# A change to a kernel

A Trainium2 kernel in raw Bass. Each change is traced through the code before it is run; then its result is given, and at the end why.

## The inputs

The reference program's inputs, by name, type and shape:

~~~text
x: float32 [2, 512, 128]
ctx_1024: float32 [2, 32, 128]
mask_BxSxS2_bf0: bool [2, 512, 32]
mask_BxS2_bf0: bool [2, 32]
mask_Bx1xSxS2_if1: int32 [2, 1, 512, 32]
L0_attn_qkv_w: float32 [384, 128]
L0_attn_qkv_b: float32 [384]
L0_attn_proj_w: float32 [128, 128]
L0_attn_proj_b: float32 [128]
L0_xattn_Wq: float32 [128, 128]
L0_xattn_bq: float32 [128]
L0_xattn_Wk: float32 [128, 128]
L0_xattn_bk: float32 [128]
L0_xattn_Wv: float32 [128, 128]
L0_xattn_bv: float32 [128]
L0_xattn_Wo: float32 [128, 128]
L0_xattn_bo: float32 [128]
L0_ffn_w1: float32 [512, 128]
L0_ffn_b1: float32 [512]
L0_ffn_w2: float32 [128, 512]
L0_ffn_b2: float32 [128]
L1_attn_Wq: float32 [128, 128]
L1_attn_Wk: float32 [128, 128]
L1_attn_Wv: float32 [128, 128]
L1_attn_Wo: float32 [128, 128]
L1_attn_bo: float32 [128]
L1_xattn_Wv: float32 [128, 128]
L1_xattn_Wk: float32 [128, 128]
L1_xattn_Wq: float32 [128, 128]
L1_xattn_Wo: float32 [128, 128]
L1_xattn_bo: float32 [128]
L1_ffn_W1: float32 [512, 128]
L1_ffn_b1: float32 [512]
L1_ffn_W2: float32 [128, 512]
L1_ffn_b2: float32 [128]
~~~

## The kernel

This version passes the check below. Parts that the changes do not touch are left out, as marked.

~~~python
from contextlib import ExitStack
import numpy as np
import concourse.bass as bass
from concourse import mybir
from concourse.alu_op_type import AluOpType as ALU
F32 = mybir.dt.float32
BF16 = mybir.dt.bfloat16
U8 = mybir.dt.uint8
I32 = mybir.dt.int32
ACT = mybir.ActivationFunctionType
AX = mybir.AxisListType
RMAX = bass.bass_isa.ReduceOp.max
RADD = bass.bass_isa.ReduceOp.add
B, S, D, H, S2, F = 2, 512, 128, 16, 32, 512
HD = D // H
P = 128
NT = B * S // P
TB = S // P
T = B * S
FC = F // P
SCALE = 1.0 / float(np.sqrt(HD))
ATTN = {0: 0, 1: 1, 3: 2, 4: 3}
TILED = {0: 0, 1: 1, 4: 2}
OUT_W = {0: "proj", 1: "xo0", 3: "ao", 4: "xo1"}
LAG = 4
ROUND = 1.5 * 2.0 ** 23
NEG = -1e30
W_AT = {}
_c = 0
for _n, _w in (("qkv", 384), ("proj", D), ("xq0", D), ("xk0", D), ("xv0", D), ("xo0", D), ("aq", D), ("ak", D),
               ("av", D), ("ao", D), ("xq1", D), ("xk1", D), ("xv1", D), ("xo1", D)):
    W_AT[_n] = (_c, _c + _w)
    _c += _w
W_COLS = _c
C_AT = {"bq": 0, "bk": 1, "xbq": 2, "xbk": 3, "b1": 4}
C_COLS = 4 + FC
R_AT = {}
_c = 0
for _n, _w in (("qkv_b", 384), ("xbv", D), ("res0", D), ("res1", D), ("res2", D), ("res3", D), ("res4", D), ("res5", D), ("g_b1", F)):
    R_AT[_n] = (_c, _c + _w)
    _c += _w
R_COLS = _c
K_AT = {}
_c = 0
for _n, _w in (("ident", P), ("headblk", P), ("head16", H), ("pairmask", 2), ("causal", P), ("causalT", P),
               ("blkK", H * S2), ("blkV", 4 * (D + H)), ("rep", H * S2)):
    K_AT[_n] = (_c, _c + _w)
    _c += _w
K_COLS = _c
K_FIRST = K_AT["causal"][0]
QKV_W = 3 * D
def constants():
    k = np.zeros((P, K_COLS), np.float32)
    p = np.arange(P)
    def put(name, a):
        k[:, K_AT[name][0]:K_AT[name][1]] = a.reshape(P, -1)
    put("ident", np.eye(P))
    put("headblk", (p[:, None] // HD == p[None, :] // HD))
    put("head16", (p[:, None] // HD == np.arange(H)[None, :]))
    put("pairmask", (p[:, None] // HD % 2 == np.arange(2)[None, :])
        & ((p[:, None] < 16 * PRODUCTS) | ((p[:, None] // 16 == PRODUCTS) & (p[:, None] % HD < 3))))
    put("causal", np.where(p[None, :] > p[:, None], NEG, 0.0))
    put("causalT", np.where(p[:, None] > p[None, :], NEG, 0.0))
    hk = np.arange(H * S2)
    put("blkK", (p[:, None] // HD == hk[None, :] // S2))
    v = np.zeros((P, 4, D + H))
    for j in range(4):
        v[:, j, :D] = (p[None, :] // HD == 4 * j + p[:, None] // S2)
        v[:, j, D:] = (np.arange(H)[None, :] == 4 * j + p[:, None] // S2)
    put("blkV", v)
    put("rep", np.where(p[:, None] < S2, p[:, None] == hk[None, :] % S2, 0.0))
    return k
PRODUCTS = 6
K_STACKS = ((0, 3), (3, 2), (5, 1))
K_READS = len(K_STACKS)
PAIRS = H // 2
ROWS1 = 16 * PRODUCTS
ROWS2 = ROWS1 + 16
COL1 = {3: 0, 2: 512, 0: 896, 1: 1024}
COL2 = {0: 0, 1: 512, 3: 896, 2: 1024}
HEADW = 1280
NH = B * H
QUAD = 4
EW = 32
LEAD = 5
def build(nc, x, xT, wT, cols, rows, consts, ctxT, w1, w2, g1, g2, m0, m1, out):
    ctx = ExitStack()
    with ctx:
        def sb(name, shape, dt=F32):
            return ctx.enter_context(nc.sbuf_tensor(name, shape, dt))
        names = {}
        def sem(name):
            if name not in names:
                names[name] = ctx.enter_context(nc.semaphore(name))
            return names[name]
        ps = ctx.enter_context(nc.psum_tensor("ps", [P, 8, 512], F32))
        bounceQ = nc.dram_tensor("bounceQ", (B, PRODUCTS * P, S), BF16, kind="Internal").ap()
        bounceK = nc.dram_tensor("bounceK", (B, 3 * P, S), BF16, kind="Internal").ap()
        def bank(n):
            return ps[:, n, :]
        W = sb("W", [P, W_COLS])
        C = sb("C", [P, C_COLS])
        R = sb("R", [P, R_COLS])
        K = sb("K", [P, K_COLS])
        XTQ = sb("XTQ", [P, 3 * T])
        XT = [XTQ[:, i * T:(i + 1) * T] for i in range(2)]
        QT = XTQ[:, 2 * T:3 * T]
        PE_ = XTQ[:, 0:2 * HEADW].rearrange("p (a n) -> p a n", a=2)
        X = [sb(f"X{i}", [P, NT, D]) for i in range(2)]
        XB = sb("XB", [P, NT, D])
        RES = sb("RES", [P, NT, D])
        rest = RES[:, :, :].rearrange("p (a t) d -> p a (t d)", a=2)
        stats = sb("stats", [P, NT, 6])
        mv = sb("mv", [P, NT, 2])
        rstd = sb("rstd", [P, NT])
        half = sb("half", [P, NT])
        varp = sb("varp", [P, NT])
        nmean = sb("nmean", [P, NT])
        nbias = sb("nbias", [P, NT])
        ATT = sb("ATT", [P, NT, D])
        ATTT = sb("ATTT", [P, T])
        identB = sb("identB", [P, P], BF16)
        causalB = sb("causalB", [P, P], BF16)
        causalTB = sb("causalTB", [P, P], BF16)
        repB = sb("repB", [S2, H * S2], BF16)
        eps1 = sb("eps1", [P, 1])
        HH = sb("HH", [P, FC * T])
        QKV = HH[:, 0:NT * 3 * D].rearrange("p (t c) -> p t c", t=NT)
        KS = HH[:, :].bitcast(BF16).rearrange("p (h n) -> p h n", h=PAIRS)
        scratch = sb("scratch", [P, 3 * T])
        KT, QE, KE = (scratch[:, i * T:(i + 1) * T] for i in range(3))
        SS = scratch[:, 0:T].rearrange("p (a h k) -> p a h k", a=2, h=H)
        PP = scratch[:, T:2 * T].rearrange("p (a n) -> p a n", a=2)
        PT = scratch[:, 2 * T:3 * T].rearrange("p (a n) -> p a n", a=2)
        parts = scratch[:, :].bitcast(BF16).rearrange("p (a c n) -> p a c n", a=2, c=3)
        QC, KC = parts[:, 0], parts[:, 1]
        KUall = [sb(f"KU{u}", [P, PAIRS * T], BF16) for u in range(2)]
        KU = [a[:, :].rearrange("p (h n) -> p h n", h=PAIRS) for a in KUall]
        HQ = KUall[0][:, 0:FC * T]
        XQ = KUall[0][:, 4 * T:5 * T]
        XQT = KUall[0][:, 5 * T:6 * T]
        xqf = KUall[0][:, 6 * T:8 * T].bitcast(F32)
        WNAMES = ("w1n", "w2n", "g1n", "g2n")
        WN = {n: KUall[1][:, 2 * F * i:2 * F * (i + 1)].bitcast(F32) for i, n in enumerate(WNAMES)}
        WQ = {n: KUall[1][:, F * (8 + i):F * (9 + i)] for i, n in enumerate(WNAMES)}
# ... lines 146 to 159 left out
        CT = sb("CT", [P, B * S2])
        CR = sb("CR", [P, B, 4, S2])
        xk = sb("xk", [P, 2, B * S2])
        KB = sb("KB", [P, 2, B, H, S2])
        VB = sb("VB", [P, 2, B, 4, D + H])
# ... lines 165 to 171 left out
        MB = sb("MB", [S2, 2, T], BF16)
# ... lines 173 to 175 left out
        VA = sb("VA", [P, NT, H, EW])
        QS = sb("QS", [P, PAIRS, T], BF16)
        negm = sb("negm", [P, NT, H])
        nrest = sb("nrest", [P, TB, QUAD])
        NS = sb("NS", [P, NT, H, HD], BF16)
        OT = sb("OT", [P, S])
        rz = sb("rz", [P, 2, TB, QUAD])
        WQT = {n: sb(n + "t", [P, F], BF16) for n in WN}
# ... lines 184 to 190 left out
        HQT = sb("HQT", [P, 2, F], BF16)
# ... lines 192 to 199 left out
        def w(name):
            return W[:, W_AT[name][0]:W_AT[name][1]]
        def row(name):
            return R[:, R_AT[name][0]:R_AT[name][1]]
        def k(name):
            return K[:, K_AT[name][0]:K_AT[name][1]]
        def tile(t, n=P):
            return slice(t * n, (t + 1) * n)
        def batch(b):
            return slice(b * TB, (b + 1) * TB)
        def heads(a):
            return a.unsqueeze(2).to_broadcast([P, a.shape[1], HD])
        def split(a, n):
            return a.rearrange("p (a b) -> p a b", b=n)
        block = ctx.enter_context(nc.Block())
        @block.sync
        def _(sp):
# ... lines 217 to 228 left out
            for n, a in (("w1n", w1), ("w2n", w2), ("g1n", g1), ("g2n", g2)):
                src = a.rearrange("(j p) d -> p j d", p=P) if a.shape[0] == F else a
                dst = split(WN[n][:, :], D) if a.shape[0] == F else WN[n][:, :]
                sp.dma_start(dst, src).then_inc(sem(n + "_loaded"), 16)
            sp.wait_ge(sem("ks_ones"), 1)
            for b in range(B):
                sl = slice(b * S, (b + 1) * S)
                first = 0
                for part, signal in enumerate(("q_high", "q_middle", "q_split")):
                    sp.wait_ge(sem(signal), b + 1)
                    times = 3 - part
# ... lines 240 to 258 left out
        def _(pool):
            chain = [0]
            def step(ins):
                chain[0] += 1
                ins.then_inc(sem("pool_step"), 1)
                pool.wait_ge(sem("pool_step"), chain[0])
# ... lines 265 to 270 left out
            pool.wait_ge(sem("consts0_loaded"), 16)
            nc.gpsimd.tensor_copy(identB[:, :], k("ident")).then_inc(sem("identB_ready"), 1)
            pool.wait_ge(sem("ctx_loaded"), 16)
            for b in range(B):
                last = nc.gpsimd.tensor_copy(CR[:, b, :, :], CT[:, tile(b, S2)].unsqueeze(1).to_broadcast([P, 4, S2]))
            last.then_inc(sem("ctxrep_ready"), 1)
            pool.wait_ge(sem("consts_loaded"), 16)
            nc.gpsimd.tensor_copy(causalB[:, :], k("causal"))
            nc.gpsimd.tensor_copy(causalTB[:, :], k("causalT")).then_inc(sem("causal_ready"), 1)
            nc.gpsimd.tensor_copy(repB[:, :], k("rep")[0:S2, :]).then_inc(sem("rep_ready"), 1)
# ... lines 281 to 313 left out
            def integers(n, g, scales, ternary):
                for j in range(scales):
                    sl = slice(j * F // scales, (j + 1) * F // scales)
                    last = nc.gpsimd.tensor_scalar(wtmp[:, sl], WN[g][:, sl], winv[:, n + j:n + j + 1], ROUND, ALU.mult, ALU.add)
                step(last)
                if ternary:
                    step(nc.gpsimd.tensor_scalar(wtmp[:, :], wtmp[:, :], ROUND + 1.0, ROUND - 1.0, ALU.min, ALU.max))
                nc.gpsimd.tensor_scalar(WQ[g][:, :], wtmp[:, :], ROUND, None, ALU.subtract).then_inc(sem(g + "_quantised"), 1)
                pool.wait_ge(sem(g + "_quantised"), 1)
# ... lines 323 to 326 left out
            for n, g, scales in ((0, "w1n", FC), (FC, "w2n", 1)):
                pool.wait_ge(sem(g + "_scaled"), 1)
                integers(n, g, scales, False)
            ln_pool(0)
            pool.wait_ge(sem("g1n_scaled"), 1)
            integers(5, "g1n", 1, True)
            pool.wait_ge(sem("g2n_scaled"), 1)
            integers(6, "g2n", 1, True)
            ln_pool(1)
            pool.wait_ge(sem("xmax_ready"), 1)
# ... lines 337 to 342 left out
        def _(act):
            def ln_apply(l):
                act.wait_ge(sem("ln_rstd"), B * l + 1)
                for t in range(TB):
                    last = nc.scalar.activation(X[(l + 1) % 2][:, t, :], RES[:, t, :], ACT.Identity,
                                                bias=nbias[:, t:t + 1], scale=rstd[:, t:t + 1])
                last.then_inc(sem("ln_applied0"), 1)
            def weights_copy(first):
                for n in (first, first + 1):
                    act.wait_ge(sem("wT_psum"), n + 1)
                    nc.scalar.copy(WQT[WNAMES[n]][:, :], bank(n).bitcast(BF16)[:, 0:F]).then_inc(sem("wT_ready"), 1)
            def xt_copy(l, b):
                act.wait_ge(sem("xT_psum"), B * (l - 1) + b + 1)
                nc.scalar.copy(XT[l % 2][:, b * S:(b + 1) * S], bank(4 + b)).then_inc(sem("xT_ready"), 1)
            def att_copy(l, b):
                act.wait_ge(sem("attT_psum"), B * ATTN[l] + b + 1)
                nc.scalar.copy(ATTT[:, b * S:(b + 1) * S], bank(4 + b)).then_inc(sem("attT_ready"), 1)
            def cross(l, n):
                for b in range(B):
                    xt_copy(l, b)
                    act.wait_ge(sem("xq_psum"), B * n + b + 1)
                    nc.scalar.activation(QT[:, b * S:(b + 1) * S], bank(4 + b), ACT.Identity,
                                         bias=C[:, 2:3] if n == 0 else 0.0).then_inc(sem("xq_ready"), 1)
                for t in range(NT):
                    act.wait_ge(sem("xs_shifted"), NT * n + t + 1)
# ... lines 368 to 392 left out
            for n in range(2):
                act.wait_ge(sem("xk_psum"), 2)
                nc.scalar.activation(xk[:, n, :], ps[:, 7, n * 64:n * 64 + 64], ACT.Identity,
                                     bias=C[:, 3:4] if n == 0 else 0.0).then_inc(sem("xk_ready"), 1)
            act.wait_ge(sem("eps_set"), 1)
            for b in range(B):
# ... lines 399 to 417 left out
            for b in range(B):
                sl = slice(b * S, (b + 1) * S)
                xt_copy(3, b)
                for n, (name, C3) in enumerate((("q", QC), ("k", KC))):
                    act.wait_ge(sem(f"a{name}_psum"), b + 1)
                    nc.scalar.copy(C3[:, 0, sl], bank(2 * n + b)).then_inc(sem(f"{name}_high"), 1)
                for n, (name, C3) in enumerate((("q", QC), ("k", KC))):
                    act.wait_ge(sem(f"{name}_rest"), b + 1)
                    nc.scalar.copy(C3[:, 1, sl], rest[:, n, :]).then_inc(sem(f"{name}_middle"), 1)
            for n in range(LEAD - 1, NH + LEAD + 1):
                c = n - LEAD
                g = (c + 1) // QUAD
                if (c + 1) % QUAD == 0 and g < NH // QUAD:
                    act.wait_ge(sem("negm_psum"), g + 1)
                    r = g * QUAD % H // 2
# ... lines 433 to 436 left out
                if 0 <= c < NH:
# ... lines 438 to 440 left out
                    nc.scalar.activation(PE_[:, c % 2, :], ps[:, 3:6, :].rearrange("p a b -> p (a b)")[:, 0:HEADW],
                                         ACT.Exp, scale=SCALE).then_inc(sem("aexp_ready"), 1)
                if c >= QUAD and c % QUAD == 0:
                    g = c // QUAD - 1
                    act.wait_ge(sem("pv_done"), c)
# ... lines 446 to 467 left out
        def _(dve):
            chain = [0]
            def step(ins):
                chain[0] += 1
                ins.then_inc(sem("dve_step"), 1)
                dve.wait_ge(sem("dve_step"), chain[0])
# ... lines 474 to 491 left out
            def attn_residual(l, order):
                def residual(b):
                    dve.wait_ge(sem("y_psum"), B * l + b + 1)
                    dve.wait_ge(sem("xb_ready"), B * order + b + 1)
                    step(nc.vector.tensor_tensor(RES[:, batch(b), :], split(bank(4 + b), D), XB[:, batch(b), :], ALU.add))
                return residual
            def cross(l, n):
                for t in range(NT + 3):
                    if t < NT:
                        dve.wait_ge(sem("xs_psum"), NT * n + t + 1)
                        s3 = split(bank(t % 2), S2)
                        step(nc.vector.tensor_reduce(xmax[:, t, :], s3, AX.X, ALU.max))
                        if t >= 2:
                            dve.wait_ge(sem("xp_ready"), NT * n + t - 1)
# ... lines 506 to 517 left out
            def int8_scales(n, by_chunk, at):
                dve.wait_ge(sem(n + "_loaded"), 16)
                c = FC if by_chunk else 1
                step(nc.vector.tensor_reduce(wam[:, at:at + c], split(WN[n][:, :], F // c), AX.X, ALU.max,
                                             apply_absolute_value=True))
                step(nc.vector.tensor_scalar(ws[:, at:at + c], wam[:, at:at + c], 1e-8, 1.0 / 127.0, ALU.max, ALU.mult))
                nc.vector.reciprocal(winv[:, at:at + c], ws[:, at:at + c]).then_inc(sem(n + "_scaled"), 1)
            def ternary_sums():
                for n, g in enumerate(("g1n", "g2n")):
                    dve.wait_ge(sem(g + "_loaded"), 16)
                    nc.vector.tensor_reduce(gsum[:, n:n + 1], WN[g][:, :], AX.X, ALU.add, apply_absolute_value=True
                                            ).then_inc(sem("gabs_ready"), 1)
            def ternary_scales():
                for n, g in enumerate(("g1n", "g2n")):
                    dve.wait_ge(sem("gall_ready"), n + 1)
                    step(nc.vector.tensor_scalar(ws[:, 5 + n:6 + n], gall[:, n:n + 1], 1.0 / (F * D), 1e-5, ALU.mult, ALU.max))
                    nc.vector.reciprocal(winv[:, 5 + n:6 + n], ws[:, 5 + n:6 + n]).then_inc(sem(g + "_scaled"), 1)
            def block_keys():
                dve.wait_ge(sem("consts_loaded"), 16)
                for n in range(2):
                    dve.wait_ge(sem("xk_ready"), n + 1)
                    for b in range(B):
                        last = nc.vector.tensor_tensor(KB[:, n, b, :, :], split(k("blkK"), S2),
                                                       xk[:, n, tile(b, S2)].unsqueeze(1).to_broadcast([P, H, S2]), ALU.mult)
                    last.then_inc(sem("kb_ready"), 1)
            def block_values(n):
                dve.wait_ge(sem("rows_loaded"), 16)
                for b in range(B):
                    dve.wait_ge(sem("xv_psum"), 2 * B)
                    src = ps[:, 6, tile(2 * n + b)]
                    if n == 0:
                        step(nc.vector.tensor_tensor(vrow[:, b, :], src, row("xbv"), ALU.add))
                    else:
                        step(nc.vector.tensor_copy(vrow[:, b, :], src))
                    blk = split(k("blkV"), D + H)
# ... lines 553 to 574 left out
            for b in range(B):
                dve.wait_ge(sem("sum_psum"), b + 1)
                for a in range(2):
                    step(nc.vector.tensor_tensor(wcon[:, b, a, :], ps[:, 2 + b, tile(a, H)], k("head16"), ALU.mult))
                    step(nc.vector.tensor_reduce(sums[:, b, a:a + 1], wcon[:, b, a, :], AX.X, ALU.add))
                    step(nc.vector.tensor_scalar(sums[:, b, a:a + 1], sums[:, b, a:a + 1], 1e-6, None, ALU.add))
                    last = nc.vector.tensor_scalar(wcon[:, b, a, :], k("head16"), sums[:, b, a:a + 1], None, ALU.mult)
# ... lines 582 to 587 left out
            for b in range(B):
                dve.wait_ge(sem("con_psum"), b + 1)
                step(nc.vector.tensor_scalar(alloc_in[:, b, :], ps[:, 2 + b, 0:TB * H], 1e-6, 1.0, ALU.add, ALU.min))
                nc.vector.tensor_scalar(alloc_in[:, b, :], alloc_in[:, b, :], -1.0, None, ALU.max).then_inc(sem("con_clipped"), 1)
            for b in range(B):
                dve.wait_ge(sem("comp_ready"), b + 1)
# ... lines 594 to 596 left out
                last.then_inc(sem("vcomp_ready"), 1)
            int8_scales("w1n", True, 0)
            int8_scales("w2n", False, FC)
            for b in range(B):
                dve.wait_ge(sem("kv_psum"), b + 1)
# ... lines 602 to 618 left out
            dve.wait_ge(sem("ln_applied1"), 2)
            step(nc.vector.tensor_reduce(fs[:, 0:1], X[0][:, :, :], AX.XY, ALU.max))
            nc.vector.tensor_copy(fs[:, 2:3], fs[:, 0:1]).then_inc(sem("xmax_ready"), 1)
            dve.wait_ge(sem("xall_ready"), 1)
            step(nc.vector.tensor_scalar(fs[:, 4:5], fall[:, 0:1], 1e-8, 1.0 / 255.0, ALU.max, ALU.mult))
            step(nc.vector.reciprocal(fs[:, 5:6], fs[:, 4:5]))
            dve.wait_ge(sem("xT_ready"), B * 1 + 2)
            step(nc.vector.tensor_scalar(xqf[:, :], XT[0][:, :], fs[:, 5:6], 0.0, ALU.mult, ALU.max))
            nc.vector.tensor_scalar(XQT[:, :], xqf[:, :], ROUND, ROUND, ALU.add, ALU.subtract).then_inc(sem("xint_ready"), 1)
            step(nc.vector.tensor_scalar(sc1[:, :], ws[:, 0:FC], fs[:, 4:5], None, ALU.mult))
# ... lines 629 to 632 left out
            for n in range(FC * B):
                j, b = n // B, n % B
                dve.wait_ge(sem("fh_ready"), n + 1)
                last = nc.vector.tensor_reduce(hmax[:, n:n + 1], HH[:, j * T + b * S:j * T + (b + 1) * S], AX.X, ALU.max)
            step(last)
            step(nc.vector.tensor_reduce(fs[:, 1:2], hmax[:, :], AX.X, ALU.max))
            nc.vector.tensor_copy(fs[:, 3:4], fs[:, 1:2]).then_inc(sem("hmax_ready"), 1)
            dve.wait_ge(sem("hall_ready"), 1)
            step(nc.vector.tensor_scalar(fs[:, 6:7], fall[:, 1:2], 1e-8, 1.0 / 255.0, ALU.max, ALU.mult))
            step(nc.vector.reciprocal(fs[:, 7:8], fs[:, 6:7]))
            for b in range(B):
                for j in range(FC):
                    sl = slice(j * T + b * S, j * T + (b + 1) * S)
                    last = nc.vector.tensor_scalar(HH[:, sl], HH[:, sl], fs[:, 7:8], ROUND, ALU.mult, ALU.add)
                step(last)
                for j in range(FC):
                    sl = slice(j * T + b * S, j * T + (b + 1) * S)
                    last = nc.vector.tensor_scalar(HQ[:, sl], HH[:, sl], ROUND, 255.0, ALU.subtract, ALU.min)
                last.then_inc(sem("hq_ready"), 1)
            dve.wait_ge(sem("srow_psum"), 1)
            step(nc.vector.tensor_scalar(srow[:, :], ps[:, 4, 0:D], fs[:, 6:7], None, ALU.mult))
            step(nc.vector.reciprocal(irow[:, :], srow[:, :]))
            step(nc.vector.tensor_tensor(brow[:, :], row("res2"), irow[:, :], ALU.mult))
            step(nc.vector.tensor_scalar(brow[:, :], brow[:, :], ROUND, ROUND, ALU.add, ALU.subtract))
            step(nc.vector.tensor_tensor(brow[:, :], brow[:, :], srow[:, :], ALU.mult))
            step(nc.vector.tensor_tensor(XB[:, :, :], X[0][:, :, :], brow[:, :].unsqueeze(1).to_broadcast([P, NT, D]), ALU.add))
            def ffn_residual(b):
                dve.wait_ge(sem("y_psum"), B * 2 + b + 1)
                step(nc.vector.tensor_tensor(RES[:, batch(b), :], split(bank(6 + b), D),
                                             srow[:, :].unsqueeze(1).to_broadcast([P, TB, D]), ALU.mult))
                step(nc.vector.tensor_tensor(RES[:, batch(b), :], RES[:, batch(b), :], XB[:, batch(b), :], ALU.add))
            layer_norm(2, ffn_residual)
            for b in range(B):
                sl = slice(b * S, (b + 1) * S)
                for n, (name, C3) in enumerate((("q", QC), ("k", KC))):
                    dve.wait_ge(sem(f"{name}_high"), b + 1)
                    if b:
                        dve.wait_ge(sem(f"{name}_split"), b)
                    else:
                        dve.wait_ge(sem("ln_applied1"), 3)
                    nc.vector.tensor_tensor(rest[:, n, :], bank(2 * n + b), C3[:, 0, sl], ALU.subtract
                                            ).then_inc(sem(f"{name}_rest"), 1)
                for n, (name, C3) in enumerate((("q", QC), ("k", KC))):
                    dve.wait_ge(sem(f"{name}_middle"), b + 1)
                    dve.wait_ge(sem(f"{name}_rest"), b + 1)
                    nc.vector.tensor_tensor(C3[:, 2, sl], rest[:, n, :], C3[:, 1, sl], ALU.subtract
                                            ).then_inc(sem(f"{name}_split"), 1)
            for b in range(B):
                dve.wait_ge(sem("av_psum"), b + 1)
                nc.vector.tensor_copy(VA[:, b * TB:(b + 1) * TB, :, 0:HD].rearrange("p t h d -> p (t h) d"),
                                      split(bank(6 + b), HD)).then_inc(sem("va_ready"), 1)
            def mask_keys(chunk):
                b, r = chunk // (PAIRS // 2), 2 * (chunk % (PAIRS // 2))
                sl = slice(b * S, (b + 1) * S)
                dve.wait_ge(sem(f"k_stacked{b}"), 16 * K_READS)
                if chunk == 0:
                    dve.wait_ge(sem("ks_ones"), 1)
                for u in range(2):
                    last = nc.vector.tensor_scalar(KU[u][:, r:r + 2, sl], KS[:, r:r + 2, sl], k("pairmask")[:, u:u + 1], None,
                                                   ALU.mult)
                last.then_inc(sem("ku_ready"), 1)
            def head_maxima(n):
                b, h = n // H, n % H
                dve.wait_ge(sem("s_psum"), n + 1)
                at = 3 * (n % 2) if n < LEAD else 0
                flat = ps[:, at:at + 3, :].rearrange("p a b -> p (a b)")
                for i in range(TB):
                    last = nc.vector.tensor_reduce(negm[:, b * TB + i, h:h + 1], flat[:, COL1[i]:COL1[i] + P * (i + 1)],
                                                   AX.X, ALU.max, negate=True)
                last.then_inc(sem("max_ready"), 1)
            def split_maxima(g):
                dve.wait_ge(sem("max_ready"), QUAD * (g + 1))
                b, h = g * QUAD // H, g * QUAD % H
                m = negm[:, b * TB:(b + 1) * TB, h:h + QUAD]
                high, middle, low = (NS[:, b * TB:(b + 1) * TB, h:h + QUAD, c] for c in range(3))
                step(nc.vector.tensor_copy(high, m))
                step(nc.vector.tensor_tensor(nrest[:, :, :], m, high, ALU.subtract))
                step(nc.vector.tensor_copy(middle, nrest[:, :, :]))
                nc.vector.tensor_tensor(low, nrest[:, :, :], middle, ALU.subtract).then_inc(sem("ns_ready"), 1)
            def normalise(g):
                dve.wait_ge(sem("oT_psum"), g + 1)
                b, h = g * QUAD // H, g * QUAD % H
                o = bank(6 + g % 2).rearrange("p (t j e) -> p t j e", t=TB, j=QUAD)
                step(nc.vector.reciprocal(rz[:, g % 2, :, :], o[:, :, :, HD]))
                for t in range(TB):
                    last = nc.vector.tensor_tensor(split(ATT[:, b * TB + t, h * HD:(h + QUAD) * HD], HD), o[:, t, :, 0:HD],
                                                   heads(rz[:, g % 2, t, :]), ALU.mult)
                last.then_inc(sem("quad_ready"), 1)
            dve.wait_ge(sem("ns_cleared"), 1)
            for chunk in range(2):
                mask_keys(chunk)
            for n in range(NH + LEAD + 3):
                if n < NH:
                    head_maxima(n)
                    if n % QUAD == QUAD - 1:
                        split_maxima(n // QUAD)
                    if n % 2 == 0 and 2 + n // 2 < PAIRS:
                        mask_keys(2 + n // 2)
                if n >= LEAD + 2 and (n - LEAD - 2) % QUAD == QUAD - 1:
                    normalise((n - LEAD - 2) // QUAD)
            layer_norm(3, attn_residual(3, 2))
            cross(4, 1)
            layer_norm(4, attn_residual(4, 3))
            dve.wait_ge(sem("ln_applied0"), 5)
            dve.wait_ge(sem("ln_applied1"), 5)
            step(nc.vector.tensor_reduce(tsc[:, 0, :], X[1][:, :, :], AX.X, ALU.max, apply_absolute_value=True))
            step(nc.vector.tensor_scalar(tsc[:, 0, :], tsc[:, 0, :], 1e-5, 1.0 / 127.0, ALU.max, ALU.mult))
            step(nc.vector.reciprocal(tsc[:, 1, :], tsc[:, 0, :]))
            step(nc.vector.tensor_scalar(tsc[:, 0, :], tsc[:, 0, :], ws[:, 5:6], None, ALU.mult))
            for t in range(NT):
                last = nc.vector.tensor_scalar(xqf[:, tile(t)], X[1][:, t, :], tsc[:, 1, t:t + 1], ROUND, ALU.mult, ALU.add)
            step(last)
            nc.vector.tensor_scalar(XQ[:, :], xqf[:, :], ROUND, 127.0, ALU.subtract, ALU.min).then_inc(sem("gx_ready"), 1)
            for pair in range(NT // 2 + 1):
                if pair < NT // 2:
                    for t in (2 * pair, 2 * pair + 1):
                        dve.wait_ge(sem("gh_psum"), t + 1)
                        nc.vector.scalar_tensor_tensor(HH[:, t * F:(t + 1) * F], bank(t % 4), tsc[:, 0, t:t + 1], row("g_b1"),
                                                       ALU.mult, ALU.add).then_inc(sem("gh_biased"), 1)
                if pair >= 1:
                    u = 2 * (pair - 1)
                    dve.wait_ge(sem("gh_ready"), u + 2)
                    hh = HH[:, u * F:(u + 2) * F]
                    step(nc.vector.tensor_reduce(tsc[:, 2, u:u + 2], split(hh, F), AX.X, ALU.max, apply_absolute_value=True))
                    step(nc.vector.tensor_scalar(tsc[:, 2, u:u + 2], tsc[:, 2, u:u + 2], 1e-5, 1.0 / 127.0, ALU.max, ALU.mult))
                    step(nc.vector.reciprocal(tsc[:, 3, u:u + 2], tsc[:, 2, u:u + 2]))
                    for v in (u, u + 1):
# ... lines 760 to 765 left out
            def ternary_residual(b):
                dve.wait_ge(sem("gy_psum"), TB * (b + 1))
                dve.wait_ge(sem("xb_ready"), B * 4 + b + 1)
                for t in range(b * TB, (b + 1) * TB):
                    last = nc.vector.scalar_tensor_tensor(RES[:, t, :], ps[:, 6 + b, tile(t % TB)], tsc[:, 2, t:t + 1],
                                                          XB[:, t, :], ALU.mult, ALU.add)
                step(last)
            layer_norm(5, ternary_residual)
        @block.tensor
        def _(pe):
            mm = nc.tensor.matmul
            def project(dst, name, src, b):
                return mm(dst, w(name), src[:, b * S:(b + 1) * S], start=True, stop=True)
            def transpose_att(l, b):
                if l == 3:
                    pe.wait_ge(sem("quad_ready"), H // QUAD * (b + 1))
                else:
                    pe.wait_ge(sem("att_ready"), NT * TILED[l] + TB * (b + 1))
                for i in range(TB):
                    last = nc.tensor.transpose(bank(4 + b)[:, tile(i)], ATT[:, b * TB + i, :], k("ident"))
                last.then_inc(sem("attT_psum"), 1)
            def project_out(l, b):
                pe.wait_ge(sem("attT_ready"), B * ATTN[l] + b + 1)
                for i in range(TB):
                    last = mm(bank(4 + b)[:, tile(i)], ATTT[:, tile(b * TB + i)], w(OUT_W[l]), start=True, stop=True)
                last.then_inc(sem("y_psum"), 1)
            def attention_tail(l):
                for b in range(B):
                    transpose_att(l, b)
                for b in range(B):
                    project_out(l, b)
            def transpose_x(l, b):
                pe.wait_ge(sem(f"ln_applied{b}"), l)
                for i in range(TB):
                    last = nc.tensor.transpose(bank(4 + b)[:, tile(i)], X[l % 2][:, b * TB + i, :], k("ident"))
                last.then_inc(sem("xT_psum"), 1)
            def queries(l, n, b):
                transpose_x(l, b)
                pe.wait_ge(sem("xT_ready"), B * (l - 1) + b + 1)
                project(bank(4 + b), f"xq{n}", XT[l % 2], b).then_inc(sem("xq_psum"), 1)
            def cross(l, n):
                queries(l, n, 0)
                pe.wait_ge(sem("xq_ready"), B * n + 1)
                for t in range(NT + 2):
                    if t < NT:
                        if t >= 2:
                            pe.wait_ge(sem("xs_shifted"), NT * n + t - 1)
                        mm(bank(t % 2), QT[:, tile(t)], KB[:, n, t // TB, :, :].rearrange("p h k -> p (h k)"),
                           start=True, stop=False)
                        mm(bank(t % 2), MB[:, n, tile(t)], repB[:, :], start=False, stop=True).then_inc(sem("xs_psum"), 1)
                    if t == 0:
                        queries(l, n, 1)
# ... lines 818 to 831 left out
                    if t >= 2:
# ... lines 833 to 836 left out
                        for j in range(4):
                            last = mm(bank(6 + u % 2)[:, 0:D + H], PT[:, u % 2, tile(j)], VB[:, n, u // TB, j, :],
                                      start=(j == 0), stop=(j == 3))
                        last.then_inc(sem("xo_psum"), 1)
# ... lines 841 to 844 left out
            for b in range(B):
                mm(bank(2 * b), w("qkv")[:, 0:D], XT[0][:, b * S:(b + 1) * S], start=True, stop=True)
                mm(bank(2 * b + 1), w("qkv")[:, D:2 * D], XT[0][:, b * S:(b + 1) * S], start=True, stop=True
                   ).then_inc(sem("fq_psum"), 1)
            for t in range(NT):
                if t >= 4:
                    pe.wait_ge(sem("qkv_biased"), t - 3)
                mm(ps[:, 4 + t % 4, 0:3 * D], XT[0][:, tile(t)], w("qkv"), start=True, stop=True).then_inc(sem("qkv_psum"), 1)
            pe.wait_ge(sem("fqk_ready"), 2)
            for b in range(B):
                pe.wait_ge(sem("wden_ready"), b + 1)
                for a, src in enumerate((QE, KE)):
                    for i in range(TB):
                        last = mm(ps[:, b, (a * TB + i) * H:(a * TB + i + 1) * H], src[:, tile(b * TB + i)], wden[:, b, a, :],
                                  start=True, stop=True)
                last.then_inc(sem("den_psum"), 1)
            pe.wait_ge(sem("qkv_biased"), NT)
            pe.wait_ge(sem("w_loaded"), 16)
            pe.wait_ge(sem("ctx_loaded"), 16)
            for n in range(2):
                mm(ps[:, 7, n * 64:n * 64 + 64], w(f"xk{n}"), CT[:, :], start=True, stop=True).then_inc(sem("xk_psum"), 1)
            pe.wait_ge(sem("ctxrep_ready"), 1)
            for n in range(2):
                for b in range(B):
                    mm(ps[:, 6, tile(2 * n + b)], CR[:, b, :, :].rearrange("p a k -> p (a k)"), w(f"xv{n}"),
                       start=True, stop=True).then_inc(sem("xv_psum"), 1)
            for b in range(B):
                pe.wait_ge(sem("den_ready"), b + 1)
                pe.wait_ge(sem("fqk_tok"), b + 1)
                for a, (lo, d) in enumerate(((D, 1), (0, 0))):
                    for i in range(TB):
                        last = mm(ps[:, 2 + b, tile(a, H)], QKV[:, b * TB + i, lo:lo + D], den[:, b, d, tile(i, H)],
                                  start=(i == 0), stop=(i == TB - 1))
                last.then_inc(sem("sum_psum"), 1)
            pe.wait_ge(sem("den_ready"), 2)
            for b in range(B):
                pe.wait_ge(sem("wcon_ready"), b + 1)
                for a, src in enumerate((QE, KE)):
                    for i in range(TB):
                        last = mm(ps[:, (b, 2 + b)[a], tile(i, H)], src[:, tile(b * TB + i)], wcon[:, b, a, :], start=True, stop=True)
                last.then_inc(sem("con_psum"), 1)
            pe.wait_ge(sem("qkv_biased"), NT)
            pe.wait_ge(sem("ones_set"), 1)
            for b in range(B):
                pe.wait_ge(sem("vcomp_ready"), b + 1)
                for i in range(TB):
                    mm(ps[:, 4 + b, 0:D], QKV[:, b * TB + i, D:2 * D], QKV[:, b * TB + i, 2 * D:3 * D],
                       start=(i == 0), stop=(i == TB - 1))
                for i in range(TB):
                    last = mm(ps[:, 4 + b, D:D + H], ones[:, :], comp[:, b, tile(i, H)], start=(i == 0), stop=(i == TB - 1))
                last.then_inc(sem("kv_psum"), 1)
            pe.wait_ge(sem("alloc_ready"), 2)
            for b in range(B):
                pe.wait_ge(sem("kvm_ready"), b + 1)
                for i in range(TB):
                    last = mm(bank(b)[:, tile(i)], QT[:, tile(b * TB + i)], kvm[:, b, :], start=True, stop=True)
                last.then_inc(sem("fo_psum"), 1)
            attention_tail(0)
            pe.wait_ge(sem("kb_ready"), 2)
            pe.wait_ge(sem("vb_ready"), 2 * B)
            pe.wait_ge(sem("masks_ready"), 1)
            cross(1, 0)
            pe.wait_ge(sem("identB_ready"), 1)
            for n, g in enumerate(("w1n", "w2n", "g1n", "g2n")):
                pe.wait_ge(sem(g + "_quantised"), 1)
                for j in range(FC):
                    last = nc.tensor.transpose(bank(n).bitcast(BF16)[:, tile(j)], WQ[g][:, tile(j)], identB[:, :])
                last.then_inc(sem("wT_psum"), 1)
            transpose_x(2, 0)
            transpose_x(2, 1)
            pe.wait_ge(sem("wT_ready"), 2)
            pe.wait_ge(sem("xint_ready"), 1)
            for n in range(FC * B):
                j, b = n // B, n % B
                if n == 2:
                    pe.wait_ge(sem("wT_ready"), 4)
                if n >= 4:
                    pe.wait_ge(sem("fh_ready"), n - 3)
                mm(bank(n % 4), WQT["w1n"][:, tile(j)], XQT[:, b * S:(b + 1) * S], start=True, stop=True).then_inc(sem("fh_psum"), 1)
            mm(ps[:, 4, 0:D], ws[:, FC:FC + 1].to_broadcast([P, P]), k("ident"), start=True, stop=True).then_inc(sem("srow_psum"), 1)
            for b in range(B):
                pe.wait_ge(sem("hq_ready"), b + 1)
                for i in range(TB):
                    t = b * TB + i
                    for j in range(FC):
                        last = mm(bank(6 + b)[:, tile(i)], HQ[:, j * T + t * P:j * T + (t + 1) * P], WQT["w2n"][:, tile(j)],
                                  start=(j == 0), stop=(j == FC - 1))
                last.then_inc(sem("y_psum"), 1)
            for b in range(B):
                transpose_x(3, b)
                pe.wait_ge(sem("xT_ready"), B * 2 + b + 1)
                project(bank(b), "aq", XT[1], b).then_inc(sem("aq_psum"), 1)
                project(bank(2 + b), "ak", XT[1], b).then_inc(sem("ak_psum"), 1)
                for i in range(TB):
                    last = mm(bank(6 + b)[:, tile(i)], XT[1][:, tile(b * TB + i)], w("av"), start=True, stop=True)
                last.then_inc(sem("av_psum"), 1)
            pe.wait_ge(sem("q_rest"), B)
            pe.wait_ge(sem("k_rest"), B)
            pe.wait_ge(sem("va_ready"), B)
            pe.wait_ge(sem("va_ones"), 1)
            pe.wait_ge(sem("causal_ready"), 1)
            def first_pass(n):
                b, h = n // H, n % H
                r, u = h // 2, h % 2
                t0 = b * TB
                if n >= 2:
                    pe.wait_ge(sem("max_ready"), n - 1 if n < LEAD else n)
                at = 3 * (n % 2) if n < LEAD else 0
                flat = ps[:, at:at + 3, :].rearrange("p a b -> p (a b)")
                for i in (3, 2, 0, 1):
                    o = flat[:, COL1[i]:COL1[i] + P * (i + 1)]
                    mm(o, QS[0:ROWS1, r, tile(t0 + i)], KU[u][0:ROWS1, r, t0 * P:(t0 + i + 1) * P], start=True, stop=True)
                    last = mm(o[:, i * P:(i + 1) * P], identB[:, :], causalB[:, :], start=False, stop=True,
                              skip_group_check=True)
                last.then_inc(sem("s_psum"), 1)
            def transpose_maxima(g):
                b, h = g * QUAD // H, g * QUAD % H
                pe.wait_ge(sem("ns_ready"), g + 1)
                if g >= 2:
                    pe.wait_ge(sem("quad_ready"), g - 1)
                for r in range(QUAD // 2):
                    for t in range(TB):
                        last = nc.tensor.transpose(split(bank(6 + g % 2).bitcast(BF16), S)[ROWS1:ROWS2, r, tile(t)],
                                                   NS[:, b * TB + t, h + 2 * r:h + 2 * r + 2, :].rearrange("p u c -> p (u c)"),
                                                   identB[:, :])
                last.then_inc(sem("negm_psum"), 1)
            def second_pass(c):
                b, h = c // H, c % H
                r, u = h // 2, h % 2
                t0 = b * TB
                if c % QUAD == 0:
                    pe.wait_ge(sem("negmT_ready"), c // QUAD + 1)
                if c == 0:
                    pe.wait_ge(sem("max_ready"), LEAD)
                else:
                    pe.wait_ge(sem("aexp_ready"), c)
                flat = ps[:, 3:6, :].rearrange("p a b -> p (a b)")
                for i in (0, 1, 3, 2):
                    o = flat[:, COL2[i]:COL2[i] + P * (TB - i)]
                    q = slice((t0 + i) * P, (t0 + TB) * P)
                    mm(o, KU[u][0:ROWS2, r, tile(t0 + i)], QS[0:ROWS2, r, q], start=True, stop=True)
                    last = mm(o[:, 0:P], identB[:, :], causalTB[:, :], start=False, stop=True, skip_group_check=True)
                last.then_inc(sem("sT_psum"), 1)
            def weigh(c):
                b, h = c // H, c % H
                j = h % QUAD
                pe.wait_ge(sem("aexp_ready"), c + 1)
                for i in range(TB):
                    last = mm(bank(6 + c // QUAD % 2)[EW * j:EW * (j + 1), i * P:S], VA[:, b * TB + i, h, :],
                              PE_[:, c % 2, COL2[i]:COL2[i] + P * (TB - i)], start=(i == 0), stop=(i == TB - 1))
                last.then_inc(sem("pv_done"), 1)
            def transpose_outputs(g):
                pe.wait_ge(sem("o_ready"), g + 1)
                for t in range(TB):
                    last = nc.tensor.transpose(bank(6 + g % 2)[:, tile(t)], OT[:, tile(t)], k("ident"))
                last.then_inc(sem("oT_psum"), 1)
            for n in range(NH + LEAD + 3):
                c = n - LEAD
                if n < NH and n % H == 0:
                    pe.wait_ge(sem(f"q_stacked{n // H}"), 16)
                if n < NH and n % 4 == 0:
                    pe.wait_ge(sem("ku_ready"), n // 4 + 1)
                if c >= -1 and (c + 1) % QUAD == 0 and c + 1 < NH:
                    transpose_maxima((c + 1) // QUAD)
                if n < NH:
                    first_pass(n)
                if 0 <= c < NH:
                    second_pass(c)
                if 0 <= c - 1 < NH:
                    weigh(c - 1)
                if c >= 2 and (c - 2) % QUAD == QUAD - 1:
                    transpose_outputs((c - 2) // QUAD)
            attention_tail(3)
            cross(4, 1)
            pe.wait_ge(sem("gx_ready"), 1)
            for t in range(NT):
                last = nc.tensor.transpose(bank(4).bitcast(BF16)[:, tile(t)], XQ[:, tile(t)], identB[:, :])
            last.then_inc(sem("gxT_psum"), 1)
            pe.wait_ge(sem("gxT_ready"), 1)
            for t in range(NT + LAG + 1):
                if t < NT:
                    if t >= 4:
                        pe.wait_ge(sem("gh_biased"), t - 3)
                    mm(bank(t % 4), XQT[:, tile(t)], WQT["g1n"][:, :], start=True, stop=True).then_inc(sem("gh_psum"), 1)
                if LAG <= t < NT + LAG:
                    u = t - LAG
                    pe.wait_ge(sem("ghq_ready"), u + 1)
                    if u >= 2:
                        pe.wait_ge(sem("ghT_ready"), u - 1)
                    for j in range(FC):
                        last = nc.tensor.transpose(bank(4 + u % 2).bitcast(BF16)[:, tile(j)], HQ[:, u * F + j * P:u * F + (j + 1) * P],
                                                   identB[:, :])
                    last.then_inc(sem("ghT_psum"), 1)
                if t >= LAG + 1:
                    u = t - LAG - 1
                    pe.wait_ge(sem("ghT_ready"), u + 1)
                    for j in range(FC):
                        last = mm(bank(6 + u // TB)[:, tile(u % TB)], HQT[:, u % 2, tile(j)], WQT["g2n"][:, tile(j)],
                                  start=(j == 0), stop=(j == FC - 1))
                    last.then_inc(sem("gy_psum"), 1)
def kernel(**inputs):
# ... lines 1046 to 1069 left out
    }
    nc = _bacc.Bacc("TRN2", target_bir_lowering=False, num_devices=1)
    fed, aps = {}, []
    for name, v in arrays.items():
        v = np.ascontiguousarray(v)
        fed["in_" + name] = v
        aps.append(nc.dram_tensor("in_" + name, v.shape, mybir.dt.from_np(v.dtype), kind="ExternalInput").ap())
    out = nc.dram_tensor("out_0", (B, S, D), F32, kind="ExternalOutput").ap()
# ... lines 1078 to 1081 left out
~~~

## The check

Each version is built for the chip and then run in the instruction-level simulator with its race detector on. The run must end, and the outputs must be finite and agree with the reference within bounds. A version can fail by a data race, a semaphore race, a deadlock, NaN or inf, wrong values, a read of memory that it has not written, or a refusal by the build. The simulator fills memory that was never written with NaN and refuses most reads of bytes that still belong to an earlier tile.

## Change 1, to the kernel above

~~~diff
--- before.py
+++ after.py
@@ -77,12 +77,14 @@
 ROWS1 = 16 * PRODUCTS
 ROWS2 = ROWS1 + 16
 COL1 = {3: 0, 2: 512, 0: 896, 1: 1024}
+FIRST_ORDER = (3, 2, 0, 1)
+BANK_READS = {0: 1, 1: 3, 3: 4}
 COL2 = {0: 0, 1: 512, 3: 896, 2: 1024}
 HEADW = 1280
 NH = B * H
 QUAD = 4
 EW = 32
-LEAD = 5
+LEAD = 6
 def build(nc, x, xT, wT, cols, rows, consts, ctxT, w1, w2, g1, g2, m0, m1, out):
     ctx = ExitStack()
     with ctx:
@@ -693,15 +695,14 @@
                 last.then_inc(sem("ku_ready"), 1)
             def head_maxima(n):
                 b, h = n // H, n % H
-                dve.wait_ge(sem("s_psum"), n + 1)
                 at = 3 * (n % 2) if n < LEAD else 0
                 flat = ps[:, at:at + 3, :].rearrange("p a b -> p (a b)")
-                for i in range(TB):
-                    last = nc.vector.tensor_reduce(negm[:, b * TB + i, h:h + 1], flat[:, COL1[i]:COL1[i] + P * (i + 1)],
-                                                   AX.X, ALU.max, negate=True)
-                last.then_inc(sem("max_ready"), 1)
+                for place, i in enumerate(FIRST_ORDER):
+                    dve.wait_ge(sem("s_psum"), TB * n + place + 1)
+                    nc.vector.tensor_reduce(negm[:, b * TB + i, h:h + 1], flat[:, COL1[i]:COL1[i] + P * (i + 1)],
+                                            AX.X, ALU.max, negate=True).then_inc(sem("max_ready"), 1)
             def split_maxima(g):
-                dve.wait_ge(sem("max_ready"), QUAD * (g + 1))
+                dve.wait_ge(sem("max_ready"), TB * QUAD * (g + 1))
                 b, h = g * QUAD // H, g * QUAD % H
                 m = negm[:, b * TB:(b + 1) * TB, h:h + QUAD]
                 high, middle, low = (NS[:, b * TB:(b + 1) * TB, h:h + QUAD, c] for c in range(3))
@@ -947,16 +948,16 @@
                 b, h = n // H, n % H
                 r, u = h // 2, h % 2
                 t0 = b * TB
-                if n >= 2:
-                    pe.wait_ge(sem("max_ready"), n - 1 if n < LEAD else n)
+                previous = n - 2 if n <= LEAD else n - 1
                 at = 3 * (n % 2) if n < LEAD else 0
                 flat = ps[:, at:at + 3, :].rearrange("p a b -> p (a b)")
-                for i in (3, 2, 0, 1):
+                for place, i in enumerate(FIRST_ORDER):
+                    if previous >= 0 and place in BANK_READS:
+                        pe.wait_ge(sem("max_ready"), TB * previous + BANK_READS[place])
                     o = flat[:, COL1[i]:COL1[i] + P * (i + 1)]
                     mm(o, QS[0:ROWS1, r, tile(t0 + i)], KU[u][0:ROWS1, r, t0 * P:(t0 + i + 1) * P], start=True, stop=True)
-                    last = mm(o[:, i * P:(i + 1) * P], identB[:, :], causalB[:, :], start=False, stop=True,
-                              skip_group_check=True)
-                last.then_inc(sem("s_psum"), 1)
+                    mm(o[:, i * P:(i + 1) * P], identB[:, :], causalB[:, :], start=False, stop=True,
+                       skip_group_check=True).then_inc(sem("s_psum"), 1)
             def transpose_maxima(g):
                 b, h = g * QUAD // H, g * QUAD % H
                 pe.wait_ge(sem("ns_ready"), g + 1)
@@ -975,7 +976,7 @@
                 if c % QUAD == 0:
                     pe.wait_ge(sem("negmT_ready"), c // QUAD + 1)
                 if c == 0:
-                    pe.wait_ge(sem("max_ready"), LEAD)
+                    pe.wait_ge(sem("max_ready"), TB * LEAD)
                 else:
                     pe.wait_ge(sem("aexp_ready"), c)
                 flat = ps[:, 3:6, :].rearrange("p a b -> p (a b)")
~~~

### Trace

**Step 1. The hunks, in order.**
- Constants: `FIRST_ORDER = (3, 2, 0, 1)` and `BANK_READS = {0: 1, 1: 3, 3: 4}` are new, and `LEAD` goes from 5 to 6. `LEAD` shifts the loops of the PE, ACT and DVE streams and the bank choice `at`.
- `head_maxima`: one wait on `s_psum` per row tile instead of one per head, reads in `FIRST_ORDER`, and one `max_ready` increment per reduce. It touches PSUM banks 0-5 and `negm`.
- `split_maxima`: its wait on `max_ready` is scaled by `TB`.
- `first_pass`: the single wait before the head becomes waits at places 0, 1 and 3, and `s_psum` is incremented per tile.
- `second_pass`: its wait at `c == 0` becomes `TB * LEAD`.

**Step 2. Which bank does each place use?** From `COL1`, with 512 fp32 per bank:
- place 0, i=3: columns 0-511, bank at+0.
- place 1, i=2: columns 512-895, bank at+1.
- place 2, i=0: columns 896-1023, bank at+1.
- place 3, i=1: columns 1024-1279, bank at+2.

Places 1 and 2 therefore share a bank. The order 3, 2, 0, 1 is the same as in the old PE loop.

**Step 3. Do the reuse waits cover the banks' previous tenant?** The line is `previous = n - 2 if n <= LEAD else n - 1`.
- n=0 and n=1 give negative values and no wait.
- n=2 gives 0; both use banks 0-2.
- n=5 gives 3; both use banks 3-5.
- n=6 has `at = 0`, and the last tenant of banks 0-2 is head 4, which is n-2.
- n=7 gives 6, and the last trip n=31 gives 30; all of these use banks 0-2.

For n=7, place 0 waits for 4·6+1 = 25, after the read of i=3 in bank 0. Place 1 waits for 27, after i=3, 2 and 0, which covers both reads of bank 1. Place 2 is covered by the wait at place 1. Place 3 waits for 28. The DVE issues the reduces in this order and its queue is FIFO, so the counts name the right reads. Cross-head reuse is ordered.

**Step 4. Are the scaled totals right?** Each head adds 4 to `max_ready`. `split_maxima(0)` waits for 4·4·1 = 16, reached by heads 0-3, and it is called after `head_maxima(3)`. The last, g=7, waits for 128 = 32·4. `second_pass(0)` waits for 24, which is heads 0-5; head 5 is the last first-pass tenant of banks 3-5. Since `first_pass(6)` uses banks 0-2, `second_pass(0)` may take 3-5. All counts agree.

**Step 5. Can LEAD = 6 deadlock?** At PE trip n, `first_pass(n)` needs at most the maxima of n-1, which the DVE issues at trip n-1 before that trip's `normalise`. At n=4g+8+3, `normalise(g)` waits for `oT_psum` g+1. PE calls `transpose_outputs(g)` at c-2 = 4g+3, so n = 4g+11, the same trip. There `head_maxima(n)` precedes `normalise`, so PE gets through `first_pass(n)` first.

`transpose_maxima(g)` runs at n = 4g+5. It needs `ns_ready` g+1 from DVE trip 4g+3, and `quad_ready` g-1 from `normalise(g-2)` at n = 4g+3. Both are earlier. `mask_keys(k)` runs at n = 2(k-2), before PE needs it at n = 4k. Loop ends are written in `LEAD` and shift together. No cycle appears in the printed lines. The ACT lines 433-436, 438-440 and 446-467 are left out and nothing is assumed about them.

**Step 6. Does the per-tile signal release a read too early?** Data first. For each tile, the score matmul is followed by the causal matmul, which carries the increment:

`skip_group_check=True).then_inc(sem("s_psum"), 1)`

PE matmuls complete in program order, so `s_psum >= 4n + place + 1` means that tile is complete. The bytes each reduce reads are final. `start=True` of i=0 clears written-bits over bank at+1, but tile i=2 has already finished accumulating, so no value is lost there.

**Step 7. Does the per-tile signal also keep engines out of each other's bank?** Take n=0, `at = 0`.
- PE place 0 writes bank 0 and `s_psum` becomes 1. The DVE reads bank 0 while PE writes bank 1: different banks.
- PE place 1 writes bank 1, columns 0-383 within the bank, and `s_psum` becomes 2.
- DVE place 1: `dve.wait_ge(sem("s_psum"), TB * n + place + 1)` is satisfied at 2, and the `tensor_reduce` reads bank 1, columns 0-383.
- PE place 2: `place in BANK_READS` is false for 2, so there is no wait. It writes bank 1, columns 384-511, first the score matmul and then the causal matmul.

Does anything order the DVE read of place 1 against the PE writes of place 2? The DVE's wait for 2 does not require 3. PE has no wait on `max_ready` between its places 1 and 2. Nothing does.

The columns are disjoint, but both accesses span 128 partitions, hence every quadrant of bank 1. The Trainium skill's PSUM page says a TensorE write and a VectorE read in one bank and quadrant at once collide even at disjoint columns. The hardware does not arbitrate, and the page says to guard by bank and quadrant rather than by address. The old `wait_ge(sem("s_psum"), n + 1)` came after all four tiles and gave that order; the new one drops it.

**Step 8. Is this a matter of rare timing?** At n=0 the DVE may still be in its first reduce over 512 elements of bank 0 while PE writes place 2, so the overlap in time depends on speed. The missing edge does not: it recurs for all 32 heads, at n=1 in bank 4 and at n=31 in bank 1. A later wait, `TB * previous + BANK_READS[1]`, protects only the next tenant of the bank, not place 2 of the same head.

The other neighbours are clean. The reduce of place 2 waits for 4n+3, after both tiles of bank at+1, and PE then moves to bank at+2. The place 3 reduce waits for the last tile.

**Step 9. Semaphores and operands.** `s_psum` is incremented only by PE and `max_ready` only by DVE, each on one in-order stream, so no wait can be met by a different engine's increment. `negm` is written column by column as before. Operand shapes are unchanged, and the new names are plain constants defined before use.

**Step 10. Weighing.** Reuse counts, totals and the longer lead all close. What remains is the DVE reduce of i=2 against the PE matmuls of i=0 in the same bank, unordered in every head from n=0. Values would probably still be finite and right in a simulator, so the likely failure is the race detector reporting a PSUM bank conflict. The remaining doubt is whether the detector judges by bank or by bytes. The forecast is a data race.

Verdict before the run: it fails with a data race (chance of passing: 13 in 100).

### Result

The version failed with a data race.

~~~text
PsumBankConflict: PSUM bank conflict (core 0): DVE READ(ps) and the earlier PE WRITE(ps) both use PSUM bank 1, partitions 0-31, and nothing orders them: the earlier instruction is PE instruction #303 and engine DVE is only synchronized with PE instructions through #301.
Prior Instruction I-2185 :  PE Matmult out=[dt.float32@ps_set+896:[[4096, 128], [1, 128]]] in=[dt.bfloat16@causalB_set:[[128, 128], [1, 128]], dt.bfloat16@identB_set:[[128, 128], [1, 128]]] start_tensor_calc=False stop_tensor_calc=True tile_size=(128, 128) tile_position=(0, 0)  update:S[s_psum]++1
Current Instruction I-1119 : DVE TensorReduce wait:S[s_psum]>=2 out=[dt.float32@negm_set+32:[[128, 128], [1, 1]]] in=[dt.float32@ps_set+512:[[4096, 128], [1, 384]]] op=AluOpType.max axis=AxisListType.X negate=True  update:S[max_ready]++1
~~~

## Trying a fix

Step 7 found it: in bank 1 the DVE reduce of columns 512-895, released at `s_psum` 2, is unordered against PE #303, the causal matmul at column 896. The reduce must wait for both tiles, count 3; `BANK_READS` holds that total. A PE wait would undo more overlap.

~~~diff
--- before.py
+++ after.py
@@ -699,5 +699,6 @@
                 flat = ps[:, at:at + 3, :].rearrange("p a b -> p (a b)")
                 for place, i in enumerate(FIRST_ORDER):
-                    dve.wait_ge(sem("s_psum"), TB * n + place + 1)
+                    if place in BANK_READS:
+                        dve.wait_ge(sem("s_psum"), TB * n + BANK_READS[place])
                     nc.vector.tensor_reduce(negm[:, b * TB + i, h:h + 1], flat[:, COL1[i]:COL1[i] + P * (i + 1)],
                                             AX.X, ALU.max, negate=True).then_inc(sem("max_ready"), 1)
~~~

The DVE now waits for 4n+1, 4n+3 and 4n+4. Its first read of each bank follows every PE write of that head there, and place 2 is covered by the wait for 4n+3. PE reaches 4n+3 without needing the delayed read, so no cycle arises. Next-head waits remain valid. The remaining risk is a fault that `LEAD = 6` causes through the left-out ACT lines, hidden so far by the early stop. Chance of passing: 89 in 100.

The patched version passed the check.

The run confirms that the detector finds order between the DVE reads and the PE writes of each bank, and that `LEAD = 6` passes with the left-out ACT lines; the patched version was not run on a chip. The patch cures the fault. It gives up only the overlap of the i=2 reduce with the i=0 matmuls, which was the race; the signals per tile stay. No other printed place needs mending.

## Why change 1 failed

The rule comes from the message and from the Trainium skill's PSUM page: engines must be kept apart by bank and quadrant, and disjoint columns do not help. A run on a chip could be harmed: the page measures `PSUM_COLLISION` for a TensorE write against a VectorE read at disjoint columns, mostly with wrong data read. The original kernel was protected by `dve.wait_ge(sem("s_psum"), n + 1)`, signalled after all four tiles.

The trace in hindsight. Step 7 decided it, and the message names its pair at head 0. Step 10's doubt is settled: the detector judges by bank and partitions, not by bytes, since columns 512-895 and 896-1023 share no bytes. The waits of 25, 27 and 28 for head 7, 16 and 128 for `split_maxima`, and 24 for `second_pass(0)` recount correctly, as do the trips 4g+5, 4g+3 and 4g+11 of step 5. Step 5 set the left-out ACT lines aside; the patched version shows that they cause no deadlock with `LEAD = 6`. No second fault was named.

To carry over. When a per-group PSUM signal is split into per-tile signals, list which tiles share a bank and a quadrant, and check that the reader of one tile waits for every write there that nothing on the producer's side orders after the read. Disjoint columns do not separate two engines in one bank and quadrant.
